# A change to a kernel

A Trainium2 kernel in raw Bass. Each change is traced through the code before it is run; then its result is given, and at the end why.

## The inputs

From the reference program:

~~~python
kernel_name = 'mk_pixart_resid_d2_seqx_r4_76b3ec'
~~~

The reference program's inputs, by name, type and shape:

~~~text
x: float32 [1, 2048, 256]
ctx_1024: float32 [1, 1601, 256]
condB_tau: float32 [1]
fside_BxS2_0: float32 [1, 1601]
condB_pt: float32 [1]
_lenS2: int32 [1]
L0_xcond_Wq: float32 [256, 256]
L0_xcond_bq: float32 [256]
L0_xcond_Wk: float32 [256, 256]
L0_xcond_bk: float32 [256]
L0_xcond_Wv: float32 [256, 256]
L0_xcond_bv: float32 [256]
L0_xcond_Wo: float32 [256, 256]
L0_xcond_bo: float32 [256]
L0_ffn_router_w: float32 [8, 256]
L0_ffn_router_b: float32 [8]
L0_ffn_expert_w: float32 [8, 256, 256]
L0_ffn_expert_b: float32 [8, 256]
L1_xcond_W_a: float32 [256, 256]
L1_xcond_W_c: float32 [256, 512]
L1_ffn_slot_init: float32 [64, 256]
L1_ffn_w1: float32 [512, 128]
L1_ffn_b1: float32 [128]
L1_ffn_w2: float32 [128, 64]
L1_ffn_b2: float32 [64]
L1_ffn_tau: float32 [1]
L1_ffn_Wih: float32 [768, 256]
L1_ffn_Whh: float32 [768, 256]
L1_ffn_bih: float32 [768]
L1_ffn_bhh: float32 [768]
L1_ffn_wq: float32 [256, 64]
L1_ffn_bq: float32 [64]
L1_ffn_wk: float32 [256, 64]
L1_ffn_bk: float32 [64]
L1_ffn_wv: float32 [256, 256]
L1_ffn_bv: float32 [256]
L1_ffn_ln_g: float32 [256]
L1_ffn_ln_b: float32 [256]
L1_ffn_wvp: float32 [256, 256]
L1_ffn_bvp: float32 [256]
L1_ffn_wo: float32 [256, 256]
L1_ffn_bo: float32 [256]
~~~

## The kernel

This version passes the check below. Parts that the changes do not touch are left out, as marked.

~~~python
from contextlib import ExitStack
import concourse.bass as bass
from concourse import mybir
F32 = mybir.dt.float32
BF16 = mybir.dt.bfloat16
I32 = mybir.dt.int32
ALU = mybir.AluOpType
ACT = mybir.ActivationFunctionType
AX = mybir.AxisListType
P = 128
T, D = 2048, 256
S = 1601
H, E = 16, 16
KT = D // P
CT = 512
NC = T // CT
TT = CT // P
HG = 4
# ... lines 19 to 24 left out
NS, TOPK = 64, 8
DQ, DH = 64, 128
# ... lines 27 to 32 left out
RING = 3
# ... lines 34 to 36 left out
K_PARTS = len(PART_OF_ROW)
# ... lines 38 to 99 left out
JOBS += [("gb0", f"e{NE - 1}", 4, 4), ("gb1", "gb0", 2, 4), ("t2a", "gb1", 11, 3), ("t2b", "t2a", 2, 3),
         ("score0", "t2b", 3, 3), ("score1", "score0", 2, 3), ("aTa", "score1", 13, 3), ("aTb", "aTa", 2, 3),
         ("z0", "aTb", 3, 9), ("z1", "z0", 8, 9), ("t3a", "z1", 20, 3), ("t3b", "t3a", 2, 3), ("h", "t3b", 3, 5),
         ("logits", "h", 6, 2), ("slots", "logits", 14, 6), ("alphaT", "slots", 4, 3)]
def places():
    fixed = sorted([(q, q + 3) for q in O_AT] + [(q, q + 2) for q in M_AT])
    ring, at = [(0, 0), (0, 0)], {}
    for name, after, lag, hold in JOBS:
# ... lines 108 to 115 left out
        at[name] = q
# ... lines 117 to 119 left out
def job_numbers():
    order = [("m", 0)]
    for c in range(NC):
# ... lines 123 to 129 left out
        if c == 0:
            first = len(order)
# ... lines 132 to 134 left out
    numbers = {job: (0, i) for i, job in enumerate(order[:first])}
    numbers.update({job: (1 - i % 2, i // 2 + (first if i % 2 else 0)) for i, job in enumerate(order[first:])})
# ... lines 137 to 143 left out
HALF_JOBS = (["ot", "y", "t1", "router", "e0", "e1", "gateT"] + [f"e{i}" for i in range(2, NE // 2)]
             + ["gb", "t2", "score", "aT", "z", "t3", "h", "logits", "slots", "alphaT"])
HALF_JOB = {name: divmod(i, 2)[::-1] for i, name in enumerate(HALF_JOBS)}
HALF_BANKS = ((RING, 0), (RING + 1, 1))
# ... lines 148 to 153 stand in the diff
    with ExitStack() as ctx:
        def sb(name, shape, dt=F32):
            return ctx.enter_context(nc.sbuf_tensor(name, shape, dt))
        def ps(name, shape, dt=F32):
# ... lines 158 to 160 left out
        q_parts = nc.dram_tensor("q_parts", (3, D, T), BF16, kind="Internal").ap()
        d_parts = nc.dram_tensor("d_parts", (3, ST * P), BF16, kind="Internal").ap()
        x3_dram = nc.dram_tensor("x3", (T, D), F32, kind="Internal").ap().rearrange("(a p) d -> p a d", p=P)
        x_dram = io["x"].rearrange("(a p) d -> p a d", p=P)
# ... lines 165 to 167 left out
        qst = sb("q_stack", [P, NG, HG, CT], BF16)
        v_sb = sb("v_heads", [P, ST, H, 32])
        probs_raw = sb("probs", [P, 2 * HG * CT])
# ... lines 171 to 175 left out
        attc_raw = sb("attn_chunk", [P, NG * CT])
        att = attc_raw[:, 0:2 * CT].rearrange("p (t d) -> p t d", t=TT)
        attT = attc_raw[:, 2 * CT:4 * CT].rearrange("p (k n) -> p k n", k=KT)
        o_raw = sb("o_unnormed", [P, CT])
# ... lines 180 to 186 stand in the diff
                  for places in ([(kst_raw, 3 * HG * S // 2 + a * (S + 1) // 2) for a in range(3)],
                                 [(alphaT_raw, 0), (alphaT_raw, (S + 1) // 2), (attc_raw, 0)])]
        q_part = [raw[:, at:at + 3 * CT // 2].bitcast(BF16).rearrange("p (a t) -> p a t", a=3)
                  for raw, at in ((probs_raw, KT * S), (kst_raw, 3 * HG * S // 2 + 3 * (S + 1) // 2))]
        xb = sb("xb", [P, TT, D])
        xn = sb("xn", [P, TT, D + 1])
        xnT = sb("xnT", [P, KT, CT])
        work = sb("work", [P, TT, W])
        work2 = sb("work2", [P, TT, W])
        hT = sb("hT", [P, CT])
        q32 = work[:].rearrange("p t w -> p (t w)").rearrange("p (m n) -> p m n", m=2)
        rest = work2[:].rearrange("p t w -> p (t w)").rearrange("p (m n) -> p m n", m=2)
        ident = sb("ident", [P, P])
# ... lines 200 to 209 left out
        wa = attc_flat[:, 3 * CT:3 * CT + KT * D].rearrange("p (k n) -> p k n", k=KT)
# ... lines 211 to 253 left out
        lg, lgr, elg, alpha = (work[:].rearrange("p t w -> p (t w)")[:, TT * NS * i:TT * NS * (i + 1)]
# ... lines 255 to 257 left out
        at = [0]
        def late(n_rows, *shape):
            n = 1
            for x in shape:
                n *= x
            a = kst_raw[0:n_rows, at[0]:at[0] + n]
            at[0] += n
            assert at[0] <= H * S // 2
            if len(shape) == 2:
                a = a.rearrange("p (a b) -> p a b", a=shape[0])
            return a
# ... lines 269 to 275 stand in the diff
        b_qk = late(DQ, 2)
        rz, gate_n, hid_n, s_new, comm, y_ln = late(NS, 2 * D), late(NS, D), late(NS, D), late(NS, D), late(NS, D), late(NS, D)
        vec = late(NS, D)
        sT = late(P, KT, NS)
# ... lines 280 to 286 stand in the diff
        ps_m = ps("ps_m", [P, RING + 2, CT])
        ps_o = ps("ps_o", [P, CT])
        ps_x = ps_m[:, RING + 1, :]
        names = """ld_const ld_early ld_cond ld_encwin ld_expert ld_delta delta_stored ld_delta_k ld_ones ld_fill ld_k ld_slot
# ... lines 291 to 299 left out
            p_gh p_wvo p_wvo_sb p_t p_tb
            p_si p_siT_ps p_siT p_gi p_rz p_sig p_npre p_n p_snew p_snT_ps p_snT p_qkv p_qkT p_lg
            p_nmax p_exp p_attn p_attT_ps p_attT p_comm p_var p_rstd p_y p_yT_ps p_yT
            p_svo p_svo_sb out_psum out_ready out_stored""".split()
# ... lines 304 to 314 left out
        def bank(job, c):
            return ps_m[:, RING + JOB[job, c][0], :]
# ... lines 317 to 324 left out
        def taken(ins, job, c):
            ins.then_inc(bank_taken[JOB[job, c][0]], 1)
# ... lines 327 to 333 left out
        def half_bank(job, h):
            return ps_m[:, HALF_BANKS[h][HALF_JOB[job][0]], :]
# ... lines 336 to 343 left out
        def takes_half(ins, job, h):
            ins.then_inc(half_taken[h][HALF_JOB[job][0]], 1)
# ... lines 346 to 350 left out
        def tiles(h):
            return slice(HT * h, HT * h + HT)
        def cols(h):
            return slice(HC * h, HC * h + HC)
        def of_half(h, i):
            return work[:, tiles(h), :].rearrange("p t w -> p (t w)")[:, HT * NS * i:HT * NS * (i + 1)]\
                .rearrange("p (t n) -> p t n", t=HT)
        block = ctx.enter_context(nc.Block())
        const_loads = [
            (iota_w[:], io["c_iota"].partition_broadcast(P)), (rank[:], io["c_rank"].partition_broadcast(P)),
            (wc[:], io["L1_W_cT"].rearrange("(k p) n -> p k n", p=P)),
            (w1[:], io["w1"].rearrange("(k p) n -> p k n", p=P)),
            (w2[:], io["w2"]),
            (rw[:], io["router_wT"].rearrange("(k p) n -> p k n", p=P)),
            (rb[:], io["router_b"].partition_broadcast(P)),
            (bo0[:], io["L0_bo"].partition_broadcast(P)),
            (b2[:], io["b2"].partition_broadcast(P)),
            (b1[:], io["b1"].rearrange("(p a) -> p a", a=1)),
            (slotT[:], io["slot_initT"].rearrange("(k p) n -> p k n", p=P)),
            (wa, io["L1_W_aT"].rearrange("(k p) n -> p k n", p=P)),
            (wo_rows[:], io["L0_WoT"].rearrange("(k p) n -> p k n", p=P)),
        ]
        eb_loads = [(eb[NX * t:NX * t + NX, t, :], io["expert_b"]) for t in range(TT)]
        slot_loads = [
            (wihT, io["WihT"].rearrange("(k p) n -> p k n", p=P)), (whhT, io["WhhT"].rearrange("(k p) n -> p k n", p=P)),
            (wqs, io["wq"].rearrange("(k p) n -> p k n", p=P)), (wks, io["wk"].rearrange("(k p) n -> p k n", p=P)),
            (wvs, io["wv"].rearrange("(k p) n -> p k n", p=P)), (wvps, io["wvp"].rearrange("(k p) n -> p k n", p=P)),
# ... lines 378 to 384 stand in the diff
        N_FILL = 16 * len(eb_loads)
        k_cols = [(i * CT, min(CT, S - i * CT)) for i in range((S + CT - 1) // CT)]
        N_BLOCKS = len(BLOCKS)
        def part(b, a):
# ... lines 389 to 392 left out
        def v_psum(i):
            return ps_m[0:rows_of(i), i % RING, 0:D] if i < V_EARLY else ps_o[0:rows_of(i), 0:D]
        def block_cols(b):
            return k_cols[BLOCKS[b][1]][1] if BLOCKS[b][0] == "K" else CT
        def k_loads(g):
            return K_PARTS + (g == 3)
        def move_k(eng, g, rows, done, first_col=0, end_col=S):
            m, first = g * HG // (P // E), g * HG % (P // E)
            for j in rows:
                eng.dma_start(kst[16 * j:16 * j + 16, HG * g:HG * g + HG, first_col:end_col],
                              k_part[m][PART_OF_ROW[j]][E * first:E * (first + HG), first_col:end_col]).then_inc(done, 16)
        def move_q(eng, g, rows):
            m, first = g * HG // (P // E), g * HG % (P // E)
            for j in rows:
                part = [a for start, a, copies in PART_GROUPS for _ in range(copies)][j]
                eng.dma_start(qst[16 * j:16 * j + 16, g, :, :], q_part[m][E * first:E * (first + HG), part, :])\
# ... lines 409 to 412 left out
        def load_q(eng, g, chunk):
            for j, part, n in PART_GROUPS:
                for i in range(n):
                    src = q_parts[part, HG * E * g:HG * E * (g + 1), chunk * CT:chunk * CT + CT]
# ... lines 417 to 419 left out
        def _(sp):
            def load_w(i, name):
                sp.dma_start(wqkv[:, i], io[name].rearrange("(k p) n -> p k n", p=P)).then_inc(w_loaded[i], 16)
            def load_ctx(i):
                at_col, n = k_cols[i]
                sp.dma_start(ctxT[:, :, at_col:at_col + n],
                             io["ctxT"].rearrange("(k p) s -> p k s", p=P)[:, :, at_col:at_col + n])\
# ... lines 427 to 439 left out
            sp.dma_start(qst[DELTA_ROW:DELTA_ROW + 3, :, :, :].rearrange("p g h t -> p g (h t)"),
                         ones_sb[0:3, :].unsqueeze(1).broadcast_to((3, NG, HG * CT))).then_inc(s["ld_ones"], 16)
# ... lines 442 to 450 left out
            rows = range(K_PARTS)
# ... lines 452 to 473 left out
            move_k(sp, 2, rows, k_loaded[2])
# ... lines 475 to 483 left out
            move_k(sp, 3, rows, k_loaded[3])
# ... lines 485 to 489 left out
            for k in range(KT):
                sp.dma_start(expert_w[:, k, :], io["expert_wT"][k]).then_inc(s["ld_expert"], 16)
# ... lines 492 to 509 left out
            sp.wait_ge(s["qk_ready"], HG * SLOTS * NC)
            for dst, src in slot_loads:
                sp.dma_start(dst, src).then_inc(s["ld_slot"], 16)
            store_x3(NC - 1)
# ... lines 514 to 526 stand in the diff
            pool.memset(eps[:], 1e-5)
            pool.memset(neg_big[:], -BIG)
            pool.memset(ones_sb, 1.0).then_inc(s["consts_set"], 1)
            pool.memset(xn[:, :, D:D + 1], 1.0)
# ... lines 531 to 563 left out
            pool.dma_start(enc_win[:], io["ctxT"].rearrange("(k p) s -> p k s", p=P)[:, :, bass.ds(w0, W)])\
# ... lines 565 to 598 left out
        def _(act):
            act.dma_start(delta_a[:], io["fside"]).then_inc(s["ld_delta"], 16)
            act.dma_start(cond[:], io["cond"]).then_inc(s["ld_cond"], 16)
            act.dma_start(win_i[:, 0:1], io["lenS2"].partition_broadcast(P)).then_inc(s["ld_cond"], 16)
            act.dma_start(ident[:], io["c_ident"]).then_inc(s["ld_early"], 16)
# ... lines 604 to 618 left out
            def block_mid(b):
                act.wait_ge(s["blk_rest"], b + 1)
                act.copy(part(b, 1), rest[:, b % 2, 0:block_cols(b)]).then_inc(s["blk_mid"], 1)
            def take_v(st):
# ... lines 623 to 626 left out
                act.copy(v_sb[0:n, st, :, 0:E], v_psum(st).rearrange("p (h e) -> p h e", h=H)).then_inc(s["v_taken"], 1)
            def step(kind, *args):
# ... lines 629 to 651 left out
                if kind == "N":
# ... lines 653 to 655 left out
                    for t in range(TT):
                        last = act.activation(xn[:, t, 0:D], (xa, xb)[i % 2][:, t, :], ACT.Identity, bias=off[:, t:t + 1],
                                              scale=rstd[:, t:t + 1])
                    last.then_inc(s["xn_ready"], 1)
                if kind == "T":
                    act.wait_ge(s["xnT_psum"], args[0] + 1)
                    act.copy(xnT[:], ps_m[:, RING:RING + 2, :]).then_inc(s["xnT_ready"], 1)
# ... lines 663 to 665 left out
                if kind == "X":
                    act.wait_ge(s["win_psum"], 2)
                    act.copy(win_v[:], ps_o[:].rearrange("p (k w) -> p k w", k=KT)).then_inc(s["win_copied"], 1)
# ... lines 669 to 677 left out
            def take_o(c, g):
# ... lines 679 to 681 left out
                act.copy(o_raw[:], ps_o[:]).then_inc(s["o_taken"], 1)
# ... lines 683 to 685 left out
            def behind(c):
# ... lines 687 to 699 left out
                taken(act.copy(gateT[:], bank("gateT", c)[0:TT * NX, 0:P]), "gateT", c)
# ... lines 701 to 707 left out
                for t in range(TT):
                    if t == 2:
                        yield AT["score1"] + 6
                    last = act.activation(work2[:, t, :], work[:, t, :], ACT.Exp, bias=st4[:, 0, t:t + 1],
                                          accum_out=rowsum[:, t:t + 1])
                last.then_inc(s["rowsum_ready"], 1)
# ... lines 714 to 717 left out
                for i in range(2):
                    yield AT[f"z{i}"] + 8
                    wait_filled(act, f"z{i}", c)
                    taken(act.activation(work[:, 2 * i:2 * i + 2, :].rearrange("p a w -> p (a w)"),
                                         bank(f"z{i}", c), ACT.Tanh), f"z{i}", c)
# ... lines 723 to 728 left out
                taken(act.activation(hT[:], bank("h", c), ACT.Gelu, bias=hbias[:, 0:1]), "h", c)
                yield AT["logits"] + 8
                act.wait_ge(s["lg_ready"], c + 1)
                for t in range(TT):
                    last = act.activation(elg[:, t, :], lg[:, t, :], ACT.Exp, bias=st4[:, 1, t:t + 1])
# ... lines 734 to 740 stand in the diff
                    g, st = k // ST, k % ST
                    if st == 1 and (g or c):
                        take_o(c, g - 1)
# ... lines 744 to 751 left out
            def take_turned(name, h, dst):
                wait_half_filled(act, name, h)
                takes_half(act.copy(dst[:, :, cols(h)], half_bank(name, h).rearrange("p (k n) -> p k n", k=KT)), name, h)
# ... lines 755 to 757 left out
            def take_gates(h):
                wait_half_filled(act, "gateT", h)
                takes_half(act.copy(gateT[0:HT * NX, :], half_bank("gateT", h)[0:HT * NX, 0:P]), "gateT", h)
            def window_exp(h):
                act.wait_ge(s["negmax_ready"], NC + h)
                act.activation(tail[:, tiles(h)], st4[:, 0, tiles(h)], ACT.Exp, bias=neg_big[:, 0:1])
                for t in range(HT * h, HT * h + HT):
                    last = act.activation(work2[:, t, :], work[:, t, :], ACT.Exp, bias=st4[:, 0, t:t + 1],
                                          accum_out=rowsum[:, t:t + 1])
                last.then_inc(s["rowsum_ready"], 1)
            def window_tanh(h):
                wait_half_filled(act, "z", h)
                takes_half(act.activation(work[:, tiles(h), :].rearrange("p a w -> p (a w)"), half_bank("z", h), ACT.Tanh), "z", h)
            def gelu(h):
                wait_half_filled(act, "h", h)
                takes_half(act.activation(hT[:, cols(h)], half_bank("h", h)[:, 0:HC], ACT.Gelu, bias=hbias[:, 0:1]), "h", h)
            def slot_exp(h):
                act.wait_ge(s["lg_ready"], NC + h)
                for t in range(HT):
                    last = act.activation(of_half(h, 2)[:, t, :], of_half(h, 0)[:, t, :], ACT.Exp,
                                          bias=st4[:, 1, HT * h + t:HT * h + t + 1])
# ... lines 779 to 786 stand in the diff
            router_exp(0)
            take_turned("t1", 1, xnT)
            take_gates(0)
            router_exp(1)
# ... lines 791 to 806 left out
            for k in range(KT):
                last = act.activation(wvo[:, k, :], ps_o[:, D * k:D * k + D], ACT.Identity, scale=slot_cols[:, 0, k:k + 1])
            last.then_inc(s["p_wvo_sb"], 1)
# ... lines 810 to 816 left out
            act.activation(att_s, ps_x[0:NS, 0:NS], ACT.Exp, bias=small[:, 2:3], scale=DQ ** -0.5,
                           accum_out=small[:, 3:4]).then_inc(s["p_exp"], 1)
        @block.tensor
        def _(pe):
            def project(b):
                kind, i, m = BLOCKS[b]
                at_col, n = k_cols[i] if kind == "K" else (0, CT)
# ... lines 824 to 946 left out
            def turn_o(n):
                pe.wait_ge(s["o_taken"], n + 1)
                bank_free(pe, "o", n)
                for t in range(TT):
                    mm = pe.transpose(bank("o", n)[:, P * t:P * t + P], o_raw[:, P * t:P * t + P], ident[:])
                filled(mm, "o", n)
            def product(out, lhsT, rhs, first=True, last=True):
                for k in range(KT):
                    mm = pe.matmul(out, lhsT[:, k, :], rhs[:, k, :], start=(first and k == 0), stop=(last and k == KT - 1))
                return mm
            def keep_warm(n, out):
                for _ in range(n):
                    pe.matmul(out, ident[:], wc[:, 0:KT, :], start=True, stop=True)
            def slot_gates():
                pe.wait_ge(s["ld_slot"], 16 * len(slot_loads))
                product(ps_e[0][0:NS, :], slotT, whhT[:, :, 0:2 * D], last=False)
                product(ps_e[1][0:NS, 0:D], slotT, whhT[:, :, 2 * D:3 * D]).then_inc(s["p_gh"], 1)
            def slot_output():
                pe.wait_ge(s["ld_slot"], 16 * len(slot_loads))
                for k in range(KT):
                    mm = product(ps_o[:, D * k:D * k + D], wvpT[:, :, P * k:P * k + P], wos)
                mm.then_inc(s["p_wvo"], 1)
            def slot_columns():
                pe.wait_ge(s["ld_slot"], 16 * len(slot_loads))
                for m in range(KT):
                    mm = product(ps_e[1][:, D + m:D + m + 1], wvps[:, :, P * m:P * m + P], slot_cols[:, 1, :].unsqueeze(2))
# ... lines 973 to 979 stand in the diff
                    if t == 2:
                        yield AT[name] + 1
                    mm = pe.transpose(bank(name, c)[:, P * t:P * t + P], src[:, t, P * k:P * k + P], ident[:])
                filled(mm, name, c)
            def rows_by(name, c, tiles, rows, weights):
                bank_free(pe, name, c)
                for i, t in enumerate(tiles):
                    if i:
                        yield AT[name] + i
                    for k in range(KT):
                        mm = pe.matmul(bank(name, c)[:, D * i:D * i + D], rows[:, k, P * t:P * t + P], weights[:, k, :],
                                       start=(k == 0), stop=(k == KT - 1))
                filled(mm, name, c)
            def behind(c):
# ... lines 994 to 1016 left out
                for t in range(TT):
                    for k in range(KT):
                        mm = pe.matmul(bank("router", c)[:, NX * t:NX * t + NX], xnT[:, k, P * t:P * t + P],
# ... lines 1020 to 1061 left out
                for i in range(2):
# ... lines 1063 to 1067 left out
                    for t in range(2):
                        tok = P * (2 * i + t)
                        o = bank(name, c)[:, D * t:D * t + D]
                        for k in range(KT):
                            yield AT[name] + 4 * t + k
                            pe.matmul(o, aT[:, k, tok:tok + P], win_v[:, k, :], start=(k == 0), stop=False)
                        for k in range(KT):
                            yield AT[name] + 4 * t + 2 + k
                            mm = pe.matmul(o, xnT[:, k, tok:tok + P], wc[:, KT + k, :], start=False, stop=(k == KT - 1))
# ... lines 1077 to 1086 left out
                for half in range(2):
                    at = slice(half * CT // 2, half * CT // 2 + CT // 2)
                    for k in range(KT):
                        yield AT["h"] + 2 * half + k
                        mm = pe.matmul(bank("h", c)[:, at], w1[:, k, :], xnT[:, k, at], start=(k == 0), stop=(k == KT - 1))
# ... lines 1092 to 1095 left out
                for t in range(TT):
                    mm = pe.matmul(bank("logits", c)[:, NS * t:NS * t + NS], hT[:, P * t:P * t + P], w2[:],
# ... lines 1098 to 1102 left out
                for t in range(TT):
                    yield AT["slots"] + t
                    mm = pe.matmul(bank("slots", c)[0:NS, 0:D + 1], alpha[:, t, :], xn[:, t, :],
                                   start=(t == 0), stop=(t == TT - 1))
# ... lines 1107 to 1114 stand in the diff
                for k in range(SLOTS):
                    g, st = k // ST, k % ST
                    n = rows_of(st)
                    if st == 0:
# ... lines 1119 to 1138 left out
            def turned_half(name, h, src):
                half_free(pe, name, h)
                for k in range(KT):
                    for t in range(HT):
                        mm = pe.transpose(half_bank(name, h)[:, HC * k + P * t:HC * k + P * t + P],
                                          src[:, HT * h + t, P * k:P * k + P], ident[:])
# ... lines 1145 to 1148 left out
            def rows_half(name, h, after, rows, weights):
                wait_half_taken(pe, after, h)
                half_free(pe, name, h)
                for t in range(HT):
                    for k in range(KT):
                        mm = pe.matmul(half_bank(name, h)[:, D * t:D * t + D], rows[:, k, HC * h + P * t:HC * h + P * t + P],
# ... lines 1155 to 1164 left out
            def expert_half(i, h):
                half_free(pe, f"e{i}", h)
                tok, j = HC * h + P * (i // 4), i % 4
# ... lines 1168 to 1171 left out
            def gates_half(h):
                pe.wait_ge(s["gate_ready"], NC + h)
                half_free(pe, "gateT", h)
                fills_half(pe.transpose(half_bank("gateT", h)[0:HT * NX, 0:P], hot8[:, tiles(h), :].rearrange("p t e -> p (t e)"),
                                        ident[:]), "gateT", h)
            def bias_half(h):
                wait_half_taken(pe, "gateT", h)
                half_free(pe, "gb", h)
                for t in range(HT):
                    mm = pe.matmul(half_bank("gb", h)[:, D * t:D * t + D], gateT[0:HT * NX, :], eb[0:HT * NX, t, :],
                                   start=True, stop=True)
                fills_half(mm, "gb", h)
            def window_half(h):
                half_free(pe, "z", h)
                for t in range(HT):
                    tok = HC * h + P * t
                    o = half_bank("z", h)[:, D * t:D * t + D]
                    for k in range(KT):
                        pe.matmul(o, xnT[:, k, tok:tok + P], wc[:, KT + k, :], start=(k == 0), stop=False)
                    if t == 0:
                        wait_half_taken(pe, "aT", h)
                    for k in range(KT):
                        mm = pe.matmul(o, attT[:, k, tok:tok + P], win_v[:, k, :], start=False, stop=(k == KT - 1))
                fills_half(mm, "z", h)
            def hidden_half(h):
                wait_half_taken(pe, "t3", h)
                half_free(pe, "h", h)
                for k in range(KT):
                    mm = pe.matmul(half_bank("h", h)[:, 0:HC], w1[:, k, :], xnT[:, k, cols(h)], start=(k == 0), stop=(k == KT - 1))
                fills_half(mm, "h", h)
            def logits_half(h):
                wait_half_taken(pe, "h", h)
                half_free(pe, "logits", h)
                for t in range(HT):
                    mm = pe.matmul(half_bank("logits", h)[:, NS * t:NS * t + NS], hT[:, HC * h + P * t:HC * h + P * t + P], w2[:],
                                   start=True, stop=True)
                fills_half(mm, "logits", h)
            def slots_half(h):
                pe.wait_ge(s["alpha_ready"], NC + h)
                half_free(pe, "slots", h)
                for t in range(HT):
                    mm = pe.matmul(half_bank("slots", h)[0:NS, 0:D + 1], of_half(h, 3)[:, t, :], xn[:, HT * h + t, :],
                                   start=(t == 0), stop=(t == HT - 1))
# ... lines 1215 to 1222 stand in the diff
            pe.wait_ge(s["max_taken"], UNITS * NG * NC)
            turned_half("ot", 0, att)
            turned_half("ot", 1, att)
# ... lines 1226 to 1275 left out
            for name in ("slots", "alphaT"):
                wait_half_taken(pe, name, 1)
            def transpose_slots(src, ready, done):
                pe.wait_ge(s[ready], 1)
                for k in range(KT):
                    mm = pe.transpose(ps_x[:, NS * k:NS * k + NS], src[:, P * k:P * k + P], ident[0:NS, 0:NS])
                mm.then_inc(s[done], 1)
            keep_warm(2, ps_m[:, 0, :])
            transpose_slots(vec, "p_si", "p_siT_ps")
            pe.wait_ge(s["p_siT"], 1)
            product(ps_e[0][0:NS, :], sT, wihT[:, :, 0:2 * D], first=False)
            product(ps_m[0:NS, 1, 0:D], sT, wihT[:, :, 2 * D:3 * D]).then_inc(s["p_gi"], 1)
            keep_warm(4, ps_m[:, 0, :])
            transpose_slots(s_new, "p_snew", "p_snT_ps")
            pe.wait_ge(s["p_snT"], 1)
            product(ps_e[0][0:DQ, 0:NS], wqs, sT)
            product(ps_e[1][0:DQ, 0:NS], wks, sT)
            product(ps_m[0:NS, 3, 0:D], sT, wvs).then_inc(s["p_qkv"], 1)
            pe.wait_ge(s["p_qkT"], 1)
            pe.matmul(ps_x[0:NS, 0:NS], qkT[:, 0, :], qkT[:, 1, :], start=True, stop=True).then_inc(s["p_lg"], 1)
            keep_warm(1, ps_m[:, 0, :])
            pe.wait_ge(s["p_attn"], 1)
            pe.transpose(ps_x[0:NS, P:P + NS], att_s, ident[0:NS, 0:NS]).then_inc(s["p_attT_ps"], 1)
            pe.wait_ge(s["p_attT"], 1)
            pe.matmul(ps_m[0:NS, 3, 0:D], att_sT, comm, start=True, stop=True).then_inc(s["p_comm"], 1)
            keep_warm(4, ps_m[:, 0, :])
# ... lines 1302 to 1316 stand in the diff
            def split(b):
                kind, i, m = BLOCKS[b]
                n = block_cols(b)
                dve.wait_ge(s["blk_hi"], b + 1)
# ... lines 1321 to 1353 left out
            def masks():
# ... lines 1355 to 1357 left out
                dve.tensor_copy(bv_rows, bv_cols.unsqueeze(2).broadcast_to((P, KT, P)))
# ... lines 1359 to 1368 left out
            def stats(src):
# ... lines 1370 to 1373 left out
                for t in range(TT):
                    last = dve.bn_aggr(mv[:, t, :], bst[:, t, :])
                last.then_inc(s["var_ready"], 1)
            def normal(src, n):
                dve.wait_ge(s["rstd_ready"], n)
                for t in range(TT):
                    last = dve.tensor_scalar(xn[:, t, 0:D], src[:, t, :], mv[:, t, 0:1], rstd[:, t:t + 1],
                                             ALU.subtract, ALU.mult)
                last.then_inc(s["xn_ready"], 1)
# ... lines 1383 to 1398 left out
            def step(kind, *args):
# ... lines 1400 to 1415 left out
                if kind == "u":
                    dve.wait_ge(s["hb_psum"], 1)
                    dve.tensor_tensor(hbias[:], ps_x[:, 0:1], b1[:], ALU.add)
                    dve.tensor_tensor(bo0[:], bo0[:], ps_x[:, W:W + D], ALU.add).then_inc(s["hb_ready"], 1)
                if kind == "w":
                    dve.wait_ge(s["win_psum"], 1)
                    dve.tensor_tensor(win_k[:], ps_x[:].rearrange("p (k w) -> p k w", k=KT),
                                      keep[:].unsqueeze(1).broadcast_to((P, KT, W)), ALU.mult).then_inc(s["win_masked"], 1)
# ... lines 1424 to 1451 left out
            def spread_stats(src, at):
# ... lines 1453 to 1459 left out
                for t in range(TT):
                    last = dve.bn_aggr(mv[:, t, :], bst[:, t, :])
                last.then_inc(s["var_ready"], 1)
            def behind(c):
# ... lines 1464 to 1500 left out
                for i in range(NE):
                    t, j = i // 4, i % 4
                    for e in (2 * j, 2 * j + 1):
# ... lines 1504 to 1507 left out
                        last = dve.scalar_tensor_tensor(out=xb[:, t, :], in0=bank(f"e{i}", c)[:, D * (e % 2):D * (e % 2) + D],
# ... lines 1509 to 1535 left out
                for t in range(TT):
                    if t == 2:
                        yield AT["score1"] + 9
                    last = dve.tensor_scalar(work[:, t, :], work2[:, t, :], st4[:, 6, t:t + 1], None, ALU.mult)
                last.then_inc(s["a_ready"], 1)
# ... lines 1541 to 1611 left out
            def stats_half(src, h):
# ... lines 1613 to 1616 left out
                for t in range(HT * h, HT * h + HT):
                    last = dve.bn_aggr(mv[:, t, :], bst[:, t, :])
                last.then_inc(s["var_ready"], 1)
            def normal_half(src, i, h):
                dve.wait_ge(s["rstd_ready"], norm_no(i, h))
                for t in range(HT * h, HT * h + HT):
                    last = dve.tensor_scalar(xn[:, t, 0:D], src[:, t, :], mv[:, t, 0:1], rstd[:, t:t + 1], ALU.subtract, ALU.mult)
                last.then_inc(s["xn_ready"], 1)
# ... lines 1625 to 1654 left out
            def take_expert(i, h):
                t, j = HT * h + i // 4, i % 4
                for e in (2 * j, 2 * j + 1):
# ... lines 1658 to 1660 left out
                    last = dve.scalar_tensor_tensor(out=xb[:, t, :], in0=half_bank(f"e{i}", h)[:, D * (e % 2):D * (e % 2) + D],
# ... lines 1662 to 1672 left out
            def window_weights(h):
# ... lines 1674 to 1680 left out
                for t in range(HT * h, HT * h + HT):
                    last = dve.tensor_scalar(work[:, t, :], work2[:, t, :], st4[:, 6, t:t + 1], None, ALU.mult)
                last.then_inc(s["a_ready"], 1)
# ... lines 1684 to 1762 left out
            window_scores(1)
            normal_half(xres, 2, 0)
            window_max(1)
# ... lines 1766 to 1772 stand in the diff
            third_sum(1).then_inc(s["x3_ready"], 1)
            stats_half(xres, 1)
            add_slots(0)
            normal_half(xres, 2, 1)
# ... lines 1777 to 1783 stand in the diff
            dve.tensor_scalar(small[:, 0:1], slot_acc[:, D:D + 1], 1e-8, None, ALU.add)
            dve.drain()
            dve.reciprocal(small[:, 1:2], small[:, 0:1])
            dve.drain()
            dve.tensor_scalar(vec, slot_acc[:, 0:D], small[:, 1:2], None, ALU.mult).then_inc(s["p_si"], 1)
            def copy_T(ready, done):
                dve.wait_ge(s[ready], 1)
                dve.tensor_copy(sT, ps_x[:, 0:KT * NS].rearrange("p (k n) -> p k n", k=KT)).then_inc(s[done], 1)
            copy_T("p_siT_ps", "p_siT")
            dve.wait_ge(s["p_gi"], 1)
            dve.tensor_tensor(rz, ps_e[0][0:NS, :], b_ih[:, 0:2 * D], ALU.add).then_inc(s["p_rz"], 1)
            dve.tensor_tensor(gate_n, ps_m[0:NS, 1, 0:D], b_ih[:, 2 * D:3 * D], ALU.add)
# ... lines 1796 to 1801 left out
            dve.tensor_tensor(s_new, slot0, gate_n, ALU.subtract)
# ... lines 1803 to 1806 left out
            copy_T("p_snT_ps", "p_snT")
            dve.wait_ge(s["p_qkv"], 1)
            for i in range(2):
                dve.tensor_scalar(qkT[:, i, :], ps_e[i][0:DQ, 0:NS], b_qk[:, i:i + 1], None, ALU.add)
            dve.tensor_tensor(comm, ps_m[0:NS, 3, 0:D], b_v, ALU.add).then_inc(s["p_qkT"], 1)
            dve.wait_ge(s["p_lg"], 1)
            dve.tensor_reduce(small[:, 4:5], ps_x[0:NS, 0:NS], AX.X, ALU.max)
# ... lines 1814 to 1820 left out
            dve.tensor_copy(att_sT, ps_x[0:NS, P:P + NS]).then_inc(s["p_attT"], 1)
            dve.wait_ge(s["p_comm"], 1)
            dve.tensor_tensor(y_ln, s_new, ps_m[0:NS, 3, 0:D], ALU.add)
            dve.drain()
            dve.bn_stats(bst[0:NS, 0, :], y_ln)
            dve.drain()
# ... lines 1827 to 1840 stand in the diff
    from concourse import mybir as _mybir
    from concourse.bass_utils import run_bass_kernel_spmd
    x = {k: np.asarray(v) for k, v in inputs.items()}
    def by_rows(a):
        return a.reshape(NG, HG, E, -1).transpose(0, 2, 1, 3).reshape(a.shape)
    arrays = {
        "x": x["x"][0], "ctxT": x["ctx_1024"][0].T, "fside": np.pad(x["fside_BxS2_0"][0], (0, ST * P - S)).reshape(ST, P),
        "lenS2": x["_lenS2"],
        "cond": np.concatenate([by_rows(x["L0_xcond_bq"]).reshape(KT, P).T, by_rows(x["L0_xcond_bk"]).reshape(KT, P).T]
                               + [np.broadcast_to(x[name], (P, 1)) for name in ("condB_tau", "condB_pt", "L1_ffn_tau")]
                               + [x["L0_xcond_bv"].reshape(KT, P).T], axis=1),
        "L0_WqT": by_rows(x["L0_xcond_Wq"]).T, "L0_WkT": by_rows(x["L0_xcond_Wk"]).T, "L0_WvT": x["L0_xcond_Wv"].T,
        "L0_WoT": x["L0_xcond_Wo"].T,
        "L0_bo": x["L0_xcond_bo"],
        "router_wT": x["L0_ffn_router_w"].T, "router_b": x["L0_ffn_router_b"],
        "expert_wT": x["L0_ffn_expert_w"].transpose(2, 0, 1).reshape(KT, P, NX * D), "expert_b": x["L0_ffn_expert_b"],
        "L1_W_aT": x["L1_xcond_W_a"].T, "L1_W_cT": x["L1_xcond_W_c"].T,
        "slot_init": x["L1_ffn_slot_init"], "slot_initT": x["L1_ffn_slot_init"].T,
        "w1": x["L1_ffn_w1"], "b1": x["L1_ffn_b1"], "w2": x["L1_ffn_w2"], "b2": x["L1_ffn_b2"],
        "WihT": x["L1_ffn_Wih"].T, "WhhT": x["L1_ffn_Whh"].T,
        "bih": x["L1_ffn_bih"], "bhh": x["L1_ffn_bhh"], "wq": x["L1_ffn_wq"], "bq": x["L1_ffn_bq"],
        "wk": x["L1_ffn_wk"], "bk": x["L1_ffn_bk"], "wv": x["L1_ffn_wv"], "bv": x["L1_ffn_bv"],
        "wvp": x["L1_ffn_wvp"], "wvpT": x["L1_ffn_wvp"].T,
        "slot_cols": np.stack([x[f"L1_ffn_{name}"].reshape(KT, P).T for name in ("ln_g", "ln_b", "bvp")], axis=1),
        "wo": x["L1_ffn_wo"], "L1_bo": x["L1_ffn_bo"],
# ... lines 1866 to 1870 left out
    io = {k: nc.dram_tensor(f"in_{k}", a.shape, _mybir.dt.from_np(a.dtype), kind="ExternalInput").ap() for k, a in arrays.items()}
    io["out"] = nc.dram_tensor("out_0", (T, D), _mybir.dt.float32, kind="ExternalOutput").ap()
    build(nc, io)
    r = run_bass_kernel_spmd(nc, [{f"in_{k}": a for k, a in arrays.items()}], core_ids=[0])
    return r.results[0]["out_0"].reshape(1, T, D)
~~~

## The check

Each version is built for the chip and then run in the instruction-level simulator with its race detector on. The run must end, and the outputs must be finite and agree with the reference within bounds. A version can fail by a data race, a semaphore race, a deadlock, NaN or inf, wrong values, a read of memory that it has not written, or a refusal by the build. The simulator fills memory that was never written with NaN and refuses most reads of bytes that still belong to an earlier tile.

## Change 1, to the kernel above

~~~diff
--- before.py
+++ after.py
@@ -148,6 +148,7 @@
 HT = TT // 2
 HC = CT // 2
 NORMS = NC + 3 * (NC - 1)
+OUT_BANKS = (0, RING)
 def rows_of(st):
     return LAST if st == ST - 1 else P
 def build(nc, io):
@@ -180,7 +181,7 @@
         scratch = sb("scratch", [P, CT])
         wo_rows = sb("wo_rows", [P, KT, D])
         alphaT_raw = sb("alphaT", [P, T])
-        alphaT = alphaT_raw[0:NS + 1, :]
+        alphaT = alphaT_raw[:, 0:T // 2]
         xa = sb("xa", [P, TT, D])
         attc_flat = attc_raw[:]
         k_part = [[raw[:, at:at + (S + 1) // 2].bitcast(BF16) for raw, at in places]
@@ -269,7 +270,7 @@
         wihT, whhT = late(P, KT, 3 * D), late(P, KT, 3 * D)
         wqs, wks = late(P, KT, DQ), late(P, KT, DQ)
         wvs, wvps, wos = late(P, KT, D), late(P, KT, D), late(P, KT, D)
-        wvpT, wvo, tb = late(P, KT, D), late(P, KT, D), late(P, KT, NS)
+        wvpT, wvo, tb = late(P, KT, D), late(P, KT, D), late(P, KT, P)
         slot_cols, t_col = late(P, 3, KT), late(P, KT)
         b_ih, b_hh = late(NS, 3 * D), late(NS, 3 * D)
         b_v, slot0 = (late(NS, D) for _ in range(2))
@@ -280,7 +281,8 @@
         qkT = late(DQ, 2, NS)
         att_s = late(NS, NS)
         att_sT = late(NS, NS)
-        svo = late(NS + 1, D)
+        yT = late(P, KT, P)
+        svo, bo_rows = late(P, D), late(P, D)
         small = late(NS, 16)
         x_end = probs_raw[:].rearrange("p (a d) -> p a d", d=D)
         ps_e = [ps(f"ps_e{i}", [P, CT]) for i in range(2)]
@@ -378,7 +380,7 @@
             (wos, io["wo"].rearrange("(k p) n -> p k n", p=P)),
             (wvpT, io["wvpT"].rearrange("(k p) n -> p k n", p=P)), (slot_cols, io["slot_cols"]),
             (b_ih, io["bih"].partition_broadcast(NS)), (b_hh, io["bhh"].partition_broadcast(NS)),
-            (b_v, io["bv"].partition_broadcast(NS)), (slot0, io["slot_init"]), (svo[NS:NS + 1, :], io["L1_bo"].unsqueeze(0)), (b_qk[:, 0:1], io["bq"].rearrange("(p a) -> p a", a=1)),
+            (b_v, io["bv"].partition_broadcast(NS)), (slot0, io["slot_init"]), (bo_rows, io["L1_bo"].partition_broadcast(P)), (b_qk[:, 0:1], io["bq"].rearrange("(p a) -> p a", a=1)),
             (b_qk[:, 1:2], io["bk"].rearrange("(p a) -> p a", a=1)),
         ]
         N_CONST = 16 * len(const_loads)
@@ -514,13 +516,18 @@
             sp.wait_ge(s["x3_stored"], 16 * NC)
             sp.dma_start(x_end, x3_dram).then_inc(s["x_end_loaded"], 16)
             out = io["out"].rearrange("(a p) d -> p a d", p=P)
-            for c in range(NC):
+            def store_out(first, end):
+                sp.dma_start(out[:, first:end, :], x_end[:, first:end, :]).then_inc(s["out_stored"], 16)
+            for c in range(NC - 1):
                 sp.wait_ge(s["out_ready"], c + 1)
-                sp.dma_start(out[:, TT * c:TT * c + TT, :], x_end[:, TT * c:TT * c + TT, :]).then_inc(s["out_stored"], 16)
+                store_out(TT * c, TT * c + TT)
+            for i in range(HT):
+                sp.wait_ge(s["out_ready"], NC + i)
+                store_out(TT * (NC - 1) + 2 * i, TT * (NC - 1) + 2 * i + 2)
             for g in range(NG):
                 sp.wait_ge(q_loaded[g], 96 * NC)
                 sp.wait_ge(m_loaded[g], 32 * NC)
-            sp.wait_ge(s["out_stored"], 16 * NC)
+            sp.wait_ge(s["out_stored"], 16 * (NC + HT - 1))
         @block.gpsimd
         def _(pool):
             pool.memset(neg_half[:], -0.5)
@@ -734,7 +741,7 @@
                 last.then_inc(s["elg_ready"], 1)
                 yield AT["alphaT"] + 2
                 wait_filled(act, "alphaT", c)
-                taken(act.copy(alphaT[0:NS, c * CT:c * CT + CT], bank("alphaT", c)[0:NS, :]), "alphaT", c)
+                taken(act.copy(alphaT[:, c * HC:c * HC + HC], bank("alphaT", c)[:, 0:HC]), "alphaT", c)
             def chunk(c):
                 work = begin(behind(c - 1)) if c else None
                 for k in range(SLOTS):
@@ -779,8 +786,8 @@
                 last.then_inc(s["elg_ready"], 1)
             def take_alphaT(h):
                 wait_half_filled(act, "alphaT", h)
-                at = CT * (NC - 1) + HC * h
-                takes_half(act.copy(alphaT[0:NS, at:at + HC], half_bank("alphaT", h)[0:NS, 0:HC]), "alphaT", h)
+                at = HC * (NC - 1) + P * h
+                takes_half(act.copy(alphaT[:, at:at + P], half_bank("alphaT", h)[:, 0:P]), "alphaT", h)
             take_turned("ot", 0, attT)
             take_turned("ot", 1, attT)
             take_turned("t1", 0, xnT)
@@ -973,7 +980,7 @@
                 mm.then_inc(s["p_t"], 1)
             def slot_bias():
                 pe.wait_ge(s["p_tb"], 1)
-                product(ps_m[0:NS, 2, 0:D], tb, wos, last=False)
+                product(ps_m[:, 2, 0:D], tb, wos, last=False)
             def turned(name, c, src, k):
                 bank_free(pe, name, c)
                 for t in range(TT):
@@ -1107,8 +1114,9 @@
                 filled(mm, "slots", c)
                 yield AT["alphaT"]
                 bank_free(pe, "alphaT", c)
-                for t in range(TT):
-                    mm = pe.transpose(bank("alphaT", c)[0:NS, P * t:P * t + P], alpha[:, t, :], ident[:])
+                for t in range(0, TT, 2):
+                    mm = pe.transpose(bank("alphaT", c)[:, HT * NS * t // 2:HT * NS * t // 2 + P],
+                                      alpha[:, t:t + 2, :].rearrange("p t n -> p (t n)"), ident[:])
                 filled(mm, "alphaT", c)
             def chunk(c):
                 work = begin(behind(c - 1)) if c else None
@@ -1215,8 +1223,7 @@
                 fills_half(mm, "slots", h)
             def alphaT_half(h):
                 half_free(pe, "alphaT", h)
-                for t in range(HT):
-                    mm = pe.transpose(half_bank("alphaT", h)[0:NS, P * t:P * t + P], of_half(h, 3)[:, t, :], ident[:])
+                mm = pe.transpose(half_bank("alphaT", h)[:, 0:P], of_half(h, 3).rearrange("p t n -> p (t n)"), ident[:])
                 fills_half(mm, "alphaT", h)
             for b in range(2):
                 pe.wait_ge(bank_taken[b], 1 + max(n for bank_no, n in JOB.values() if bank_no == b))
@@ -1302,15 +1309,20 @@
             transpose_slots(y_ln, "p_y", "p_yT_ps")
             pe.wait_ge(s["p_yT"], 1)
             pe.wait_ge(s["p_wvo_sb"], 1)
-            product(ps_m[0:NS, 2, 0:D], sT, wvo, first=False).then_inc(s["p_svo"], 1)
+            product(ps_m[:, 2, 0:D], yT, wvo, first=False).then_inc(s["p_svo"], 1)
             keep_warm(1, ps_m[:, 0, :])
             pe.wait_ge(s["p_svo_sb"], 1)
             for c in range(NC):
                 if c >= 2:
                     pe.wait_ge(s["out_ready"], c - 1)
-                for t in range(TT):
-                    mm = pe.matmul(ps_m[:, 2 * (c % 2) + t // 2, D * (t % 2):D * (t % 2) + D],
-                                   alphaT[:, CT * c + P * t:CT * c + P * t + P], svo, start=True, stop=True)
+                for i in range(HT):
+                    at = HC * c + P * i
+                    for j in range(2):
+                        rows = slice(NS * j, NS * j + NS)
+                        mm = pe.matmul(ps_m[:, OUT_BANKS[c % 2] + j, D * i:D * i + D], alphaT[rows, at:at + P], svo[rows, :],
+                                       start=True, stop=True)
+                    if c == NC - 1 and i == 0:
+                        mm.then_inc(s["out_psum"], 1)
                 mm.then_inc(s["out_psum"], 1)
         @block.vector
         def _(dve):
@@ -1766,7 +1778,7 @@
             dve.wait_ge(s["p_t"], 1)
             dve.tensor_tensor(t_col, ps_e[1][:, D:D + KT], slot_cols[:, 2, :], ALU.add)
             dve.drain()
-            dve.tensor_copy(tb, t_col.unsqueeze(2).broadcast_to((P, KT, NS))).then_inc(s["p_tb"], 1)
+            dve.tensor_copy(tb, t_col.unsqueeze(2).broadcast_to((P, KT, P))).then_inc(s["p_tb"], 1)
             window_weights(1)
             slot_top(0)
             slot_weights(0)
@@ -1777,7 +1789,6 @@
             dve.tensor_tensor(b_ih[:, 0:2 * D], b_ih[:, 0:2 * D], b_hh[:, 0:2 * D], ALU.add)
             dve.wait_ge(s["p_gh"], 1)
             dve.tensor_tensor(hid_n, ps_e[1][0:NS, 0:D], b_hh[:, 2 * D:3 * D], ALU.add)
-            dve.memset(alphaT_raw[NS:NS + 1, :], 1.0)
             slot_top(1)
             slot_weights(1)
             add_slots(1)
@@ -1827,14 +1838,26 @@
             dve.bn_aggr(small[:, 7:9], bst[0:NS, 0, :]).then_inc(s["p_var"], 1)
             dve.wait_ge(s["p_rstd"], 1)
             dve.tensor_scalar(y_ln, y_ln, small[:, 7:8], small[:, 10:11], ALU.subtract, ALU.mult).then_inc(s["p_y"], 1)
-            copy_T("p_yT_ps", "p_yT")
+            dve.wait_ge(s["p_yT_ps"], 1)
+            for k in range(KT):
+                copy = dve.tensor_copy(yT[:, k, :].rearrange("p (a n) -> p a n", a=2),
+                                       ps_x[:, NS * k:NS * k + NS].unsqueeze(1).broadcast_to((P, 2, NS)))
+            copy.then_inc(s["p_yT"], 1)
             dve.wait_ge(s["p_svo"], 1)
-            dve.tensor_copy(svo[0:NS, :], ps_m[0:NS, 2, 0:D]).then_inc(s["p_svo_sb"], 1)
+            dve.tensor_tensor(svo, ps_m[:, 2, 0:D], bo_rows, ALU.add).then_inc(s["p_svo_sb"], 1)
             dve.wait_ge(s["x_end_loaded"], 16)
-            for c in range(NC):
+            def add_output(c, pairs):
+                n = len(pairs)
+                tok = x_end[:, TT * c + 2 * pairs[0]:TT * c + 2 * pairs[0] + 2 * n, :].rearrange("p (i j) d -> p j i d", j=2)
+                out = ps_m[:, OUT_BANKS[c % 2]:OUT_BANKS[c % 2] + 2, D * pairs[0]:D * pairs[0] + D * n]\
+                    .rearrange("p j (i d) -> p j i d", d=D)
+                dve.tensor_tensor(tok, tok, out, ALU.add).then_inc(s["out_ready"], 1)
+            for c in range(NC - 1):
                 dve.wait_ge(s["out_psum"], c + 1)
-                tok = x_end[:, TT * c:TT * c + TT, :].rearrange("p (b a) d -> p b (a d)", b=2)
-                dve.tensor_tensor(tok, tok, ps_m[:, 2 * (c % 2):2 * (c % 2) + 2, :], ALU.add).then_inc(s["out_ready"], 1)
+                add_output(c, (0, 1))
+            for i in range(HT):
+                dve.wait_ge(s["out_psum"], NC + i)
+                add_output(NC - 1, (i,))
 def kernel(**inputs):
     import numpy as np
     import concourse.bacc as bacc
~~~

### Trace

1. Hunks in order.
- `OUT_BANKS = (0, RING)` = (0, 3).
- `alphaT` becomes [128, 1024] of `alphaT_raw`.
- `tb` grows to [P, KT, P].
- New `yT` [P, KT, P]; `svo` becomes [P, D]; new `bo_rows` [P, D]; all from `late`.
- `slot_loads`: `bo_rows` is loaded in place of row 64 of `svo`; same number of DMAs on `ld_slot`.
- SP: `store_out`; three chunk stores plus two pair stores; final wait on `out_stored`.
- ACT `behind`: copies 256 columns, 128 partitions, into `alphaT`.
- ACT `take_alphaT`: copies 128 columns.
- PE `slot_bias`: output `ps_m[:, 2, 0:D]` on 128 partitions.
- PE `behind`: two transposes of tile pairs.
- PE `alphaT_half`: one transpose.
- PE tail: `yT` product; output matmuls on row halves into `OUT_BANKS`; one extra `out_psum` increment.
- DVE: `tb` broadcast to P.
- DVE: the ones-row memset is removed.
- DVE tail: `yT` copies, `svo` = PSUM + `bo_rows`, `add_output`.

2. Does `late` still fit? The bound is `H * S // 2` = 12808 columns. New sum: `wihT`, `whhT` 3072; `wqs`, `wks` 256 (3328); `wvs`, `wvps`, `wos` 1536 (4864); `wvpT`, `wvo` 1024, `tb` 256 (6144); `slot_cols`, `t_col` 8 (6152); `b_ih`, `b_hh` 1536 (7688); `b_v`, `slot0` 512 (8200); `b_qk` 2; `rz` 512 and five of 256 (9994); `vec` 256, `sT` 128, `qkT` 128, `att_s`, `att_sT` 128 (10634); `yT` 256, `svo`, `bo_rows` 512, `small` 16 (11418). The assert holds with 1390 columns to spare.

3. Layout of `alphaT`. In `behind`, t = 0 writes columns `HT * NS * 0 // 2` = 0..128 and t = 2 writes 2·64·2//2 = 128..256. The input `alpha[:, t:t + 2, :]` flattens to [128, 128], so partitions 0..63 hold tile t and 64..127 hold tile t+1. ACT puts chunk c at columns 256c..256c+256. For the last chunk `at` = 768 + 128h, from `of_half(h, 3)` [128, 128]. Columns 0..1024 are all written, on all partitions. PE reads `alphaT[rows, at:at + P]` with `at = HC * c + P * i`, rows 64j..64j+64: tile 2i+j of chunk c. The mapping agrees.

4. Bias. The old 65th row added `L1_bo` once per token. Now `svo` carries it on every slot row, so the token gets bias times the sum of its alpha. The lines forming `alpha` from `elg` are left out, so the sum is not shown. The removed memset carried no wait or increment. `bo_rows` is first read by DVE after `p_svo`, which follows PE instructions behind `ld_slot`; DVE itself waited `p_t`, raised by `slot_columns` after the full `ld_slot` count. The load is ordered.

5. `tb`, `yT`, `svo`. `tb` [128, 128] per k gives 128 identical output rows in bank 2, opened with `start` at k = 0 over four quadrants. The `yT` product continues with `first=False` on the same partitions and columns. `yT` holds the 64 slot columns twice, so `svo` rows 64..127 repeat rows 0..63. `copy.then_inc(s["p_yT"], 1)` sits on the second copy; the Trainium skill, PSUM — Partial Sum Buffer, gives the VectorE queue as strict FIFO. The `svo` add has one PSUM input and fp32 output in SBUF, which is legal. No printed PE line opens another group in bank 2 between the two products: `keep_warm` uses bank 0.

6. Row tiles. `lhsT` and `rhs` both start at partition 64j, so j = 0 and j = 1 are different row tiles. They write banks base+0 and base+1. Each bank is always written by one row tile: banks 0 and 3 by j = 0, banks 1 and 4 by j = 1. No two row tiles share a bank. The full-height `keep_warm(1, ps_m[:, 0, :])` precedes them and is separated by the wait on `p_svo_sb`, as before.

7. Banks 3 and 4 for c = 1. Bank 4 is `ps_x`; its last reader is the `yT` copy, which precedes the `svo` add on DVE, and PE waits `p_svo_sb`. Bank 3 was last read by the `y_ln` add, earlier still. Both are free when c = 1 writes.

8. Semaphore counts. `out_psum`: c = 0, 1, 2 give 1, 2, 3; c = 3, i = 0 gives 4; i = 1 gives 5. The trailing `then_inc` falls on the i = 1, j = 1 matmul, a different instruction from the i = 0 one. DVE waits 1, 2, 3, then `NC + i` = 4, 5. `out_ready` reaches 5; SP waits 1, 2, 3, 4, 5. `out_stored` reaches 5·16 = 80, and `16 * (NC + HT - 1)` = 80. PE waits `out_ready` ≥ 1 at c = 2 (banks 0, 1 read by add 0) and ≥ 2 at c = 3 (banks 3, 4 read by add 1). Every wait can be met and each counter has one incrementing engine; `out_stored` is awaited only at its total.

9. `add_output` indices. For pairs (0, 1): `tok` is tiles 4c..4c+4 as [p, j, i, d] with tile 2i+j; `out` is bank j, columns 256i. This matches step 3. For c = 3, pair i: tiles 12+2i..14+2i, columns 256i..256i+256 of banks 3 and 4. SP stores tiles 12..14 after `out_ready` 4 and 14..16 after 5; the second add touches other `x_end` bytes than the first store.

10. Chunks 0 to 2 against PSUM concurrency. DVE reads banks 0, 1 while PE writes 3, 4 and the reverse. Different banks, no conflict.

11. Last chunk: is a bank written while it is read? PE at c = 3 issues i = 0 (banks 3, 4, columns 0..256), with `mm.then_inc(s["out_psum"], 1)` raising 4, then goes straight on to i = 1: `ps_m[:, 3, 256:512]` and `ps_m[:, 4, 256:512]`, all 128 partitions. No wait stands between. DVE passes `dve.wait_ge(s["out_psum"], NC + i)` at 4 and runs `add_output(3, (0,))`, reading `ps_m[:, 3:5, 0:256]` on all 128 partitions. Value 4 orders the DVE read after the i = 0 matmuls only. Nothing orders it with the i = 1 matmuls: PE does not wait `out_ready` ≥ 4, and DVE does not wait for 5. The bytes are disjoint, but the Trainium skill, PSUM — Partial Sum Buffer, states that a TensorE write and a VectorE read on one bank and quadrant collide even on disjoint columns, and that PSUM is to be guarded by bank and quadrant, not by address. The missing edge is in the code whatever the timing; it remains absent even when DVE is still busy with add 2 as the matmuls finish. The old loop raised `out_psum` only after all four matmuls of a chunk, so this overlap is new.

12. Weighing. Space, shapes, counts and index maps close in steps 2 to 10; no deadlock or unwritten read appears. The value question of step 4 rests on unprinted lines and would show only at the end. The unordered pair of step 11, PE writing banks 3 and 4 while DVE reads them for the first pair of the last chunk, is met during the run and comes first. The forecast is a data race as a PSUM bank conflict.

Verdict before the run: it fails with a data race (chance of passing: 17 in 100).

### Result

The version failed with a data race.

~~~text
PsumBankConflict: PSUM bank conflict (core 0): DVE READ(ps_m) and the earlier PE WRITE(ps_m) both use PSUM bank 5, partitions 0-31, and nothing orders them: the earlier instruction is PE instruction #3478 and engine DVE is only synchronized with PE instructions through #3477.
Prior Instruction I-8867 :  PE Matmult out=[dt.float32@ps_m_set+1792:[[2560, 128], [1, 256]]] in=[dt.float32@k_stack_set+10890:[[12816, 64], [1, 256]], dt.float32@alphaT_set+896:[[2048, 64], [1, 128]]] start_tensor_calc=True stop_tensor_calc=True tile_size=(64, 128) tile_position=(0, 0) 
Current Instruction I-12186 : DVE TensorTensor wait:S[out_psum]>=4 out=[dt.float32@probs_set+3072:[[4096, 128], [1, 512]]] in=[dt.float32@probs_set+3072:[[4096, 128], [1, 512]], dt.float32@ps_m_set+1536:[[2560, 128], [512, 2], [1, 256]]] op=AluOpType.add  update:S[out_ready]++1
~~~

## Trying a fix

Step 11 found it: column 1792 of `ps_m` is bank 3, column 256, the j = 0 matmul of i = 1, unordered with the `out_psum` ≥ 4 read from column 1536. Each last pair needs its own banks; banks 0 and 1 are free at `out_ready` 3.

~~~diff
--- before.py
+++ after.py
@@ -1318,7 +1318,11 @@
                 for i in range(HT):
                     at = HC * c + P * i
+                    last_pair = c == NC - 1 and i == HT - 1
+                    base = OUT_BANKS[(c + last_pair) % 2]
+                    if last_pair:
+                        pe.wait_ge(s["out_ready"], NC - 1)
                     for j in range(2):
                         rows = slice(NS * j, NS * j + NS)
-                        mm = pe.matmul(ps_m[:, OUT_BANKS[c % 2] + j, D * i:D * i + D], alphaT[rows, at:at + P], svo[rows, :],
+                        mm = pe.matmul(ps_m[:, base + j, D * i:D * i + D], alphaT[rows, at:at + P], svo[rows, :],
                                        start=True, stop=True)
                     if c == NC - 1 and i == 0:
@@ -1850,5 +1854,6 @@
                 n = len(pairs)
                 tok = x_end[:, TT * c + 2 * pairs[0]:TT * c + 2 * pairs[0] + 2 * n, :].rearrange("p (i j) d -> p j i d", j=2)
-                out = ps_m[:, OUT_BANKS[c % 2]:OUT_BANKS[c % 2] + 2, D * pairs[0]:D * pairs[0] + D * n]\
+                base = OUT_BANKS[(c + pairs[0]) % 2]
+                out = ps_m[:, base:base + 2, D * pairs[0]:D * pairs[0] + D * n]\
                     .rearrange("p j (i d) -> p j i d", d=D)
                 dve.tensor_tensor(tok, tok, out, ALU.add).then_inc(s["out_ready"], 1)
~~~

The last pair goes to banks 0 and 1 after add 2 has read them, while DVE reads banks 3 and 4. Add 2 needs only `out_psum` 3, already raised before the new wait, so no cycle forms. Both sides compute the same base, counts stay at 5, and each row tile keeps its own banks. The remaining risk is the folded bias, which needs alpha to sum to one; that is likely. Chance of passing: 88 in 100.

The patched version passed the check.

The run confirms that the last pair, in banks 0 and 1, is ordered after add 2; nothing was run on a chip. The patch cures the fault. It gives up one overlap: the i = 1 matmuls now wait for add 2. "Add 2 needs only `out_psum` 3" omits `dve.wait_ge(s["x_end_loaded"], 16)`, which does not depend on the new wait. The remark on alpha's sum was a guess at left-out lines.

## Why change 1 failed

The Trainium skill, PSUM — Partial Sum Buffer, has the deciding rule: two engines on one bank and quadrant collide even on disjoint columns. Before the change, `out_psum` rose once per chunk, after all of its matmuls, and that protected these lines.

On a chip (not run), an overlap in time would raise `PSUM_COLLISION` and give the reader wrong data; only timing keeps the accesses apart.

The trace in hindsight. Step 11 decided it and named the reported pair. The running sum of step 2 is confirmed by the message as far as the start of `svo`: `svo` starts at 10634 + 256 = 10890, printed as `k_stack_set+10890`. Step 4 rested on left-out lines for the sum of `alpha`. The patched version keeps the same bias handling, so that doubt is settled for the check's values in the simulator, not for the chip. Step 6 leans too much on the wait on `p_svo_sb`: it stands between `keep_warm(1, ps_m[:, 0, :])` and the output matmuls in program order, but it does not wait for `keep_warm` to finish. DVE raises that count after `p_svo`, which the product in front of `keep_warm` raises, so the two writes to bank 0 are in queue order alone. The check did not object to that.

To carry over. When a change adds an earlier increment so that a reader can start on part of a PSUM result, check which banks the matmuls after that increment write. Disjoint columns of the same bank and quadrant still need an ordering between the two engines, or one of the accesses moved to another bank or quadrant.
